# A change to a kernel

A Trainium2 kernel in raw Bass. Each change is traced through the code before it is run; then its result is given, and at the end why.

## The inputs

The reference program's inputs, by name, type and shape:

~~~text
L0_attn_a_u: float32 [1, 2048, 256]
L0_attn_a_W_in: float32 [1288, 256]
L0_attn_a_conv_w: float32 [768, 4]
L0_attn_a_conv_b: float32 [768]
L0_attn_a_dt_bias: float32 [8]
L0_attn_a_A_log: float32 [8]
L0_attn_a_Dp: float32 [8]
L0_attn_a_norm_w: float32 [512]
L0_attn_a_W_out: float32 [256, 512]
L0_attn_b_norm1_w: float32 [256]
L0_attn_b_left_W: float32 [256, 256]
L0_attn_b_left_b: float32 [256]
L0_attn_b_right_W: float32 [256, 256]
L0_attn_b_right_b: float32 [256]
L0_attn_b_conv_w: float32 [4, 256]
L0_attn_b_conv_b: float32 [256]
L0_attn_b_ga_W: float32 [256, 256]
L0_attn_b_ga_b: float32 [256]
L0_attn_b_gx_W: float32 [256, 256]
L0_attn_b_gx_b: float32 [256]
L0_attn_b_a_param: float32 [256]
L0_attn_b_out_W: float32 [256, 256]
L0_attn_b_out_b: float32 [256]
L0_attn_b_norm2_w: float32 [256]
L0_attn_b_up1_W: float32 [256, 768]
L0_attn_b_up1_b: float32 [768]
L0_attn_b_up2_W: float32 [256, 768]
L0_attn_b_up2_b: float32 [768]
L0_attn_b_down_W: float32 [768, 256]
L0_attn_b_down_b: float32 [256]
L0_ffn_router_w: float32 [256, 8]
L0_ffn_gate_w: float32 [8, 256, 512]
L0_ffn_up_w: float32 [8, 256, 512]
L0_ffn_down_w: float32 [8, 512, 256]
~~~

## The kernel

This version passes the check below. Parts that the changes do not touch are left out, as marked.

~~~python
# ... lines 1 to 4 stand in the diff
I32 = mybir.dt.int32
U32 = mybir.dt.uint32
ALU = mybir.AluOpType
ACT = mybir.ActivationFunctionType
AX = mybir.AxisListType
P = 128
TOKENS, D = 2048, 256
KD = D // P
NT = TOKENS // P
NS = NT // 2
ST = 2 * P
# ... lines 16 to 22 left out
E, FI = 8, 512
# ... lines 24 to 26 left out
MAXT = NT + E + 1
ROOM = NT + 1
START = 2
def after(n):
    return START + (max(n, 0) if isinstance(n, int) else n)
# ... lines 32 to 36 left out
class Memory:
    def __init__(self, nc, ctx):
        self.nc, self.ctx = nc, ctx
    def sb(self, name, shape, dt=F32):
        return self.ctx.enter_context(self.nc.sbuf_tensor(name, shape, dt))
    def banks(self, name):
        return [self.ctx.enter_context(self.nc.psum_tensor(f"{name}{i}", [P, 512], F32)) for i in range(8)]
    def sem(self, name):
        return self.ctx.enter_context(self.nc.semaphore(name))
class Phase(Memory):
# ... lines 47 to 49 left out
    def sem(self, name):
        self.sems.append(super().sem(name))
        return self.sems[-1]
    def loop_sem(self, name):
        self.loop_sems.append(self.sem(name))
        return self.loop_sems[-1]
    def start_loop_sems(self):
        with self.nc.Block() as block:
            for n, on in enumerate((block.sync, block.scalar, block.vector, block.tensor)):
                def _(e, n=n):
                    for s in self.loop_sems[n::4]:
                        e.sem_inc(s, START)
                on(_)
    def clear(self):
        with self.nc.Block() as block:
            for n, on in enumerate((block.sync, block.scalar, block.vector, block.tensor, block.gpsimd)):
                def _(e, n=n):
                    for s in self.sems[n::5]:
                        e.sem_clear(s)
                on(_)
def make_constants(nc, m, zeros, zeros_made, cum):
    c = {
        "ident": m.sb("ident", [P, P]),
        "tri_le": m.sb("tri_le", [P, P]),
        "tri_gt": m.sb("tri_gt", [P, P]),
        "ones": m.sb("ones", [P, P]),
        "half_neg": m.sb("half_neg", [P, 2]),
        "eps": m.sb("eps", [P, 2]),
        "prio": m.sb("prio", [P, E]),
        "room": m.sb("room", [P, E]),
        "room_less1": m.sb("room_less1", [P, E]),
        "thresh": m.sb("thresh", [P, NT]),
# ... lines 82 to 112 stand in the diff
    rank_bank = rank_bank or bank
    sb = m.sb
    stats, mv, rstd, veps = (sb(tag + n, s) for n, s in (
        ("stats", [P, 2, 6]), ("mv", [P, 2, 2]), ("rstd", [P, 2, 1]), ("veps", [P, 2, 1])))
    xs, xsT = sb(tag + "xs", [P, 2, D]), sb(tag + "xsT", [P, KD, ST])
    er, sig, eq, hot, place = (sb(tag + n, [P, 2, E]) for n in "er sig eq hot place".split())
    top, best, pos, pos_i = sb(tag + "top", [P, 2]), sb(tag + "best", [P, 2]), sb(tag + "pos", [P, 2]), sb(tag + "pos_i", [P, 2], U32)
    (stats_done, mv_done, veps_done, rstd_done, xs_done, xsT_ps, xsT_done, logit_ps, er_done, step_done, rank_ps,
     cum_done, noted, scatter_seen) = (m.loop_sem(tag + n) for n in (
         "stats_done mv_done veps_done rstd_done xs_done xsT_ps xsT_done logit_ps er_done step_done rank_ps "
         "cum_done noted scatter_seen").split())
    passed_v, passed_g, scattered = m.sem(tag + "passed_v"), m.sem(tag + "passed_g"), r["scattered"][tag]
# ... lines 125 to 135 left out
    def pe_R2(pe, s):
        pe.wait_ge(xsT_done, after(s + 1))
# ... lines 138 to 173 left out
        def step(instruction):
            n[0] += 1
            instruction.then_inc(step_done, 1)
            v.wait_ge(step_done, at(s, NR, n[0]))
# ... lines 178 to 180 left out
        step = stepper(v, s, n)
# ... lines 182 to 186 left out
        step(v.tensor_tensor(eq[:, :, :], eq[:, :, :], by_tile(c["prio"][:, :]), ALU.mult))
        step(v.tensor_reduce(best[:, :], eq[:, :, :], AX.X, ALU.max))
        v.wait_ge(cum_done, after(2 * s))
        step(v.tensor_tensor(hot[:, :, :], by_tile(c["prio"][:, :]), by_expert(best[:, :]), ALU.is_equal))
# ... lines 191 to 193 left out
    def dve_R3(v, s):
        n = [HOT]
        step = stepper(v, s, n)
        v.wait_ge(rank_ps, after(s + 1))
        step(v.tensor_tensor(place[:, :, :], rank_bank[:, 0:2 * E].rearrange("p (t e) -> p t e", e=E), by_tile(c["room_less1"][:, :]), ALU.add))
# ... lines 199 to 203 left out
        v.tensor_copy(r["pos"][:, bass.ds(2 * s, 2)], pos[:, :]).then_inc(noted, 1)
    def pool_R0(g, s):
        g.wait_ge(mv_done, at(s, 2))
        g.tensor_tensor(veps[:, :, :], mv[:, :, 1:2], c["eps"][:, :].unsqueeze(2), ALU.add).then_inc(veps_done, 1)
        g.wait_ge(veps_done, after(s + 1))
        g.wait_ge(xs_done, after(2 * s))
        g.tensor_tensor(rstd[:, :, :], veps[:, :, :], c["half_neg"][:, :].unsqueeze(2), ALU.pow).then_inc(rstd_done, 1)
    def pool_R2(g, s):
        g.wait_ge(step_done, at(s, NR, HOT))
        g.wait_ge(cum_done, after(2 * s))
        g.tensor_tensor(r["cum"][:, 1, :], r["cum"][:, 0, :], hot[:, 0, :], ALU.add).then_inc(cum_done, 1)
    def pool_R3(g, s):
        g.wait_ge(rank_ps, after(s + 1))
        g.tensor_tensor(r["cum"][:, 0, :], r["cum"][:, 1, :], hot[:, 1, :], ALU.add).then_inc(cum_done, 1)
        wait_apart(g, passed_g, step_done, at(s, NR))
        for t in range(2):
            g.indirect_dma_start(slots_in[:, :], bass.IndirectOffsetOnAxis(pos_i[:, t:t + 1], 0), xs[:, t, :],
                                 None).then_inc(scattered, 16)
    def pool_R4(g, s):
# ... lines 223 to 230 stand in the diff
        m = Phase(nc, ctx)
        sb, sem = m.sb, m.sem
# ... lines 233 to 261 left out
        win_loaded = [sem(f"win_loaded{k}") for k in range(3)]
        win_ps, win_done = sem("win_ps"), sem("win_done")
        wout_loaded, wout_ps, wout_done = sem("wout_loaded"), sem("wout_ps"), sem("wout_done")
        par_loaded, par_done, waits_passed = sem("par_loaded"), sem("par_done"), sem("waits_passed")
# ... lines 266 to 270 left out
        (xt_ps, cb_ps, D_ps, xt_done, bt_done, cbm_done, L_done, M_done, xdt_done, xw_done, xD_done, sdec_done,
         yoff_ps, z_ps, tz_done, zs_done, yd_ps, st_ps, S_done, y1_done, y2_done, y3_done, yg_done, sq_done, mse_done,
         rs_done, ygT_ps, ygT_done, out_ps, x_done) = (m.loop_sem("b_" + n) for n in (
             "xt_ps cb_ps D_ps xt_done bt_done cbm_done L_done M_done xdt_done xw_done xD_done sdec_done "
             "yoff_ps z_ps tz_done zs_done yd_ps st_ps S_done y1_done y2_done y3_done yg_done sq_done mse_done "
             "rs_done ygT_ps ygT_done out_ps x_done").split())
        NDT = 13
        R = router_stage(
            m, c, w, x, r, slots_in, "ra_", b[0],
            x_wait=lambda v, s: v.wait_ge(x_done, at(s, 2)),
            pe_wait_x=lambda pe, s: pe.wait_ge(x_done, at(s, 2) if isinstance(s, int) and s == NS - 1 else at(s, 2, 3)),
# ... lines 282 to 287 stand in the diff
            for g, (r0, r1) in enumerate(((0, 4), (4, 8), (8, 11))):
                pe.wait_ge(win_loaded[g], 16 * (1 + (g == 2)))
# ... lines 290 to 305 left out
        def pe_A1(pe, s, q):
            pe.wait_ge(x_done, after(2 * s - 2))
            pe.wait_ge(R["ranks_read"], R["ranks_read_after"](s - 3))
# ... lines 309 to 314 left out
        def pe_xbc(pe, s, q, g):
# ... lines 316 to 322 left out
            bank = b[1 + g % 2]
            for j in range(2):
                col = XBC0 + (2 * g + j) * P
# ... lines 326 to 410 left out
        def pe_tile(pe, s, q, t, first=False):
# ... lines 412 to 450 left out
        def pe_end(pe):
            pe_ygT(pe, NS - 1, 1)
            pe_out(pe, NS - 1, 1)
# ... lines 454 to 459 stand in the diff
            for i in (0, 2, 4):
                act.wait_ge(win_ps, i + 1)
# ... lines 462 to 478 left out
        def act_xbc(act, s, q, g):
# ... lines 480 to 482 left out
            bank = b[1 + g % 2][:, :].rearrange("p (j t) -> p j t", j=2)
            blk = 2 * g
            act.activation(xpre[:, blk:blk + 2, TAPS - 1:], bank, ACT.Copy).then_inc(xpre_done, 1)
# ... lines 486 to 571 left out
        def act_end(act):
            act_ygT(act, NS - 1, 1)
# ... lines 574 to 579 stand in the diff
            v.memset(r["pos_i"][:, NT:NT + 2], 0)
# ... lines 581 to 591 left out
        def dve_stats(v, s, q):
            wait_apart(v, waits_passed, rstd_done, after(s))
            for t in range(2):
                v.bn_stats(stats[:, t, :], x[:, bass.ds(2 * s + t, 1), :].rearrange("p a d -> p (a d)")).then_inc(
                    stats_done, 1)
            for t in range(2):
                wait_apart(v, waits_passed, stats_done, at(s, 2, t + 1))
                v.bn_aggr(mv[:, t, :], stats[:, t, :]).then_inc(mv_done, 1)
        def dve_xn(v, s, q):
            v.wait_ge(rstd_done, after(s + 1))
            v.wait_ge(xnT_ps, after(s))
            for t in range(2):
                v.tensor_scalar(xn[:, t, :], x[:, bass.ds(2 * s + t, 1), :].rearrange("p a d -> p (a d)"),
                                mv[:, t, 0:1], rstd[:, t, :], ALU.subtract, ALU.mult).then_inc(xn_done, 1)
        def dve_conv(v, s, q, g):
            v.wait_ge(tap0_done, at(s, 3, g + 1))
# ... lines 608 to 624 left out
        def dve_dt(v, s, q):
            vv, nv, e, den, r, z, z2, p = (dtw[:, i, :] for i in range(8))
            k = [0]
            def step(instruction):
                k[0] += 1
                instruction.then_inc(dt_step, 1)
                v.wait_ge(dt_step, at(s, NDT, k[0]))
            v.wait_ge(dt_ps, at(s, 1))
            two = lambda ap: ap.unsqueeze(1).to_broadcast([P, 2, NH])
            split = lambda ap: ap.rearrange("p (a b) -> p a b", a=2)
# ... lines 635 to 733 left out
        def dve_end(v):
            R0, R1, R2, R3 = R["dve"]
            dve_x(v, NS - 1, 1)
            R2(v, NS - 2)
# ... lines 738 to 743 stand in the diff
            g_.wait_ge(veps_done, after(s + 1))
            g_.wait_ge(xn_done, after(2 * s))
            g_.tensor_tensor(rstd[:, :, :], veps[:, :, :], c["half_neg"][:, :].unsqueeze(2), ALU.pow).then_inc(
                rstd_done, 1)
        def pool_tri(g_, s, q, tiles=(0, 1)):
# ... lines 749 to 783 left out
            g_.tensor_tensor(mse[:, :], ms[:, :], c["eps"][:, 0:1], ALU.add).then_inc(mse_done, 1)
            g_.wait_ge(mse_done, after(g + 1))
            g_.wait_ge(x_done, after(g))
            g_.tensor_tensor(rs[:, :], mse[:, :], c["half_neg"][:, 0:1], ALU.pow).then_inc(rs_done, 1)
        def pool_body(g_, s, q, ahead=True, behind=2):
# ... lines 789 to 834 left out
        with nc.Block() as block:
            @block.sync
            def _(sp):
                for g, (r0, r1) in ((1, (4, 8)), (2, (8, 10)), (0, (0, 4))):
                    sp.dma_start(win_raw[:, r0:r1, :],
                                 a["W_in"][r0 * P:r1 * P, :].rearrange("(r p) d -> p r d", p=P)).then_inc(win_loaded[g], 16)
                sp.dma_start(win_raw[0:NH, 10, :], a["W_in"][DT0:DPROJ, :]).then_inc(win_loaded[2], 16)
                sp.dma_start(wout_raw, a["W_out"].rearrange("(r p) i -> p r i", p=P)).then_inc(wout_loaded, 16)
                load_router(sp)
                for k in range(3):
                    sp.wait_ge(win_loaded[k], 16 * (1 + (k == 2)))
                sp.wait_ge(wout_loaded, 16)
                for t in range(4):
# ... lines 848 to 855 stand in the diff
            @block.scalar
            def _(act):
                act.dma_start(conv_w[:, :, :], a["conv_w"].rearrange("(r p) w -> p r w", p=P)).then_inc(par_loaded, 16)
                for dst, src in ((conv_b, "conv_b"), (norm_w, "norm_w")):
                    act.dma_start(dst[:, :], a[src].rearrange("(r p) -> p r", p=P), allow_slow_non_contiguous=True).then_inc(par_loaded, 16)
                for dst, src in ((dt_bias, "dt_bias"), (neg_a, "A_log"), (d_skip, "Dp")):
                    act.dma_start(dst[:, :], a[src].partition_broadcast(P)).then_inc(par_loaded, 16)
                for t in range(4):
                    act.dma_start(x[:, 4 * t:4 * t + 4, :], a["u"][0, 4 * t * P:(4 * t + 4) * P, :].rearrange(
                        "(r p) d -> p r d", p=P)).then_inc(x_loaded[t], 16)
                act_setup(act)
                act.wait_ge(par_done, 3)
                program(act, (act_A1, group(act_xbc, 0), group(act_xbc, 1), group(act_xbc, 2), group(act_tanh, 0),
                              group(act_tanh, 1), act_dt), act_body, act_end)
# ... lines 870 to 875 stand in the diff
                        v.wait_ge(x_loaded[t], 16)
                program(v, (dve_stats, dve_xn, group(dve_conv, 0), group(dve_conv, 1), group(dve_silu, 0), group(dve_silu, 1),
                            dve_dt, group(dve_conv, 2)), dve_body, dve_end, rest_of_x)
# ... lines 879 to 958 stand in the diff
            count = load_count(e)
            with e.Fori(1, count) as s:
                up(e, s, lambda: down(e, s - 1))
            down(e, e.value_load(small_i[0:1, 2:3], min_val=NT - 1, max_val=NT + E - 2))
        def expert_of(e, s):
            return e.value_load(table[0:1, bass.ds(s, 1)], min_val=0, max_val=E - 1)
        def sp_load(sp, s):
            sp.wait_ge(xT_ps, after(s))
            row = sp.value_load(rows[0:1, bass.ds(s, 1)], min_val=0, max_val=E * ROOM - 1)
            sp.dma_start(xin[:, :], slots_in[bass.ds(row * P, P), :]).then_inc(xin_loaded, 16)
# ... lines 969 to 1005 left out
        def act_down(act, s):
# ... lines 1007 to 1009 left out
            wait_apart(act, waits_passed_a, y_done, after(s + 1))
            act.dma_start(slots_out[bass.ds(s * P, P), :], yout[:, :]).then_inc(y_stored, 16)
# ... lines 1012 to 1018 left out
        m.start_loop_sems()
# ... lines 1020 to 1054 stand in the diff
                with sp.Fori(0, count) as s:
                    sp_load(sp, s + 2)
                stores = sp.value_load(small_i[0:1, 1:2], min_val=START + 16 * NT, max_val=START + 16 * (NT + E - 1))
                wait_apart(sp, waits_passed, y_stored, stores)
                wait_apart(sp, waits_passed, xin_loaded, stores + 32)
# ... lines 1060 to 1062 left out
    for name, rows, cols in (("left_W", D, D), ("right_W", D, D), ("ga_W", D, D), ("gx_W", D, D), ("out_W", D, D),
                             ("up1_W", D, F), ("up2_W", D, F), ("down_W", F, D)):
        w[name] = m.sb("g_" + name, [P, rows // P, cols])
# ... lines 1066 to 1068 left out
        w[name] = m.sb("g_" + name, [P, n])
# ... lines 1070 to 1073 left out
        w[name] = m.sb("g_" + name, [P, D])
# ... lines 1075 to 1088 left out
def griffin_phase(nc, c, w, experts, x, r, slots):
    ident = c["ident"]
    with ExitStack() as ctx:
        m = Phase(nc, ctx)
        sb, sem, loop_sem = m.sb, m.sem, m.loop_sem
        b = m.banks("gb")
        stats, mv, rstd, veps = (sb("g_" + n, s) for n, s in (
            ("stats", [P, 2, 6]), ("mv", [P, 2, 2]), ("rstd", [P, 2, 1]), ("veps", [P, 2, 1])))
        unit, s1, eps8 = sb("g_unit", [P, 2, 1]), sb("g_s1", [P, 2, 1]), sb("g_eps8", [P, 2])
        xl, xlb = sb("g_xl", [P, 2, D]), [sb(f"g_xlb{q}", [P, 2, D]) for q in range(2)]
# ... lines 1099 to 1105 stand in the diff
        x1, x1n, x1nT = sb("g_x1", [P, 2, D]), sb("g_x1n", [P, 2, D]), sb("g_x1nT", [P, KD, ST])
        ms, mse, s2 = sb("g_ms", [P, 2]), sb("g_mse", [P, 2]), sb("g_s2", [P, 2])
        sq = sb("g_sq", [P, 2, D], mybir.dt.bfloat16)
        gl = [sb(f"g_gl{j}", [P, ST]) for j in range(3)]
        up_banks = (b[4], b[6], b[7])
        mT = sb("g_mT", [P, KU, ST])
# ... lines 1112 to 1115 left out
        S = {n: loop_sem("g_" + n) for n in names}
# ... lines 1117 to 1119 left out
        S["gathered"] = r["gathered"]
        R = router_stage(m, c, experts, x, r, slots[0], "rg_", b[5],
# ... lines 1122 to 1127 stand in the diff
        row2 = lambda ap: ap.unsqueeze(1).to_broadcast([P, 2, D])
        def pe_transposes(pe, bank, src, done):
            for t in range(2):
                for k in range(KD):
                    last = pe.transpose(bank[:, k * ST + t * P:k * ST + (t + 1) * P], src[:, t, k * P:(k + 1) * P], ident[:, :])
# ... lines 1133 to 1139 left out
        def pe_A0(pe, s, q):
            pe.wait_ge(S["xn_done"], at(s, 2))
            pe.wait_ge(R["ranks_read"], R["ranks_read_after"](s - 3))
# ... lines 1143 to 1153 left out
        def pe_out(pe, s, q):
            pe.wait_ge(S["prod_done"], after(s + 1))
# ... lines 1156 to 1173 left out
        def pe_down(pe, s):
            pe.wait_ge(S["m_done"], at(s, KU))
            pe.wait_ge(S["x_done"], after(s))
# ... lines 1177 to 1200 left out
                R3(pe, s - 1)
        def pe_end(pe):
# ... lines 1203 to 1208 stand in the diff
            act.activation(xnT[:, :, :].rearrange("p k t -> p (k t)"), b[0][:, :], ACT.Copy).then_inc(S["xnT_done"], 1)
        def act_A1(act, s, q):
# ... lines 1211 to 1214 left out
            for j in range(KD):
                act.activation(rpre[:, j, TAPS - 1:], b[1][:, j * ST:(j + 1) * ST], ACT.Identity,
                               bias=w["right_b"][:, j:j + 1]).then_inc(S["rpre_done"], 1)
                act.activation(xcv[:, j, :], b[1][:, j * ST:(j + 1) * ST], ACT.Identity,
                               scale=w["g_conv_w"][:, TAPS - 1, j:j + 1], bias=w["tap_b"][:, j:j + 1]).then_inc(S["tap0_done"], 1)
            act.wait_ge(S["lr_ps"], at(s, 2, 2))
            act.wait_ge(S["prod_done"], after(s - 1))
            for j in range(KD):
                act.activation(left[q][:, j, :], b[2][:, j * ST:(j + 1) * ST], ACT.Gelu, bias=w["left_b"][:, j:j + 1]).then_inc(
# ... lines 1224 to 1232 left out
        def act_A3(act, s, q):
            act.wait_ge(S["gates_done"], at(s, 4, 2))
            act.wait_ge(S["scan_done"], after(s))
            act.wait_ge(S["b_done"], after(s))
# ... lines 1237 to 1253 left out
        def act_up(act, s, f0):
            for f in range(f0, f0 + KU // 2):
                act.wait_ge(S["up_ps"], at(s, KU, f + 1))
                act.wait_ge(S["m_done"], after(KU * s + f - 2))
                act.activation(gl[f % 3][:, :], up_banks[f % 3][:, 0:ST], ACT.Gelu, bias=w["up1_b"][:, f:f + 1]).then_inc(
# ... lines 1259 to 1276 left out
            if ahead > 1:
                act_A1(act, s + 2, q)
# ... lines 1279 to 1284 stand in the diff
                n[0] += 1
                instruction.then_inc(setup, 1)
                v.wait_ge(setup, n[0])
            v.memset(carry[:, :], 0.0).then_inc(S["carry_done"], 1)
# ... lines 1289 to 1306 left out
        def dve_rows(v, s, q):
            v.wait_ge(S["joined"], after(2 * s - 2))
            v.tensor_copy(now_i[q][:, :], r["pos_i"][:, bass.ds(2 * s, 2)]).then_inc(S["now_done"], 1)
            v.tensor_copy(now_p[q][:, :], r["prob"][:, bass.ds(2 * s, 2)]).then_inc(S["now_done"], 1)
# ... lines 1311 to 1318 left out
        def dve_stats(v, s, q):
# ... lines 1320 to 1322 left out
            for t in range(2):
                v.bn_stats(stats[:, t, :], x[:, bass.ds(2 * s + t, 1), :].rearrange("p a d -> p (a d)")).then_inc(
# ... lines 1325 to 1328 left out
        def dve_xl(v, s, q):
            v.wait_ge(S["norm_step"], at(s, 6, 2))
            v.wait_ge(S["xlb_done"], after(s))
            for t in range(2):
                v.tensor_scalar(xl[:, t, :], x[:, bass.ds(2 * s + t, 1), :].rearrange("p a d -> p (a d)"),
                                mv[:, t, 0:1], rstd[:, t, :], ALU.subtract, ALU.mult).then_inc(S["xl_done"], 1)
# ... lines 1335 to 1340 left out
        def dve_conv(v, s, q):
            for n, tap in enumerate((2, 1, 0)):
                for j in range(KD):
                    if n:
                        v.wait_ge(S["conv_step"], at(s, 6, 2 * n + j - 1))
                    else:
                        v.wait_ge(S["tap0_done"], at(s, 2, j + 1))
                    v.scalar_tensor_tensor(out=xcv[:, j, :], in0=rpre[:, j, tap:tap + ST], scalar=w["g_conv_w"][:, tap, j:j + 1],
                                           in1=xcv[:, j, :], op0=ALU.mult, op1=ALU.add).then_inc(S["conv_step"], 1)
            v.wait_ge(S["conv_step"], at(s, 6))
# ... lines 1351 to 1357 stand in the diff
            v.wait_ge(S["root_done"], after(s))
            v.tensor_tensor(a2[:, :, :], a[:, :, :], a[:, :, :], ALU.mult).then_inc(S["a2_done"], 1)
            v.wait_ge(S["a2_done"], after(s + 1))
            v.wait_ge(S["tl_done"], at(s, 2))
            v.scalar_tensor_tensor(out=a2[:, :, :], in0=a2[:, :, :], scalar=1.0, in1=tl[:, :, :], op0=ALU.add,
                                   op1=ALU.mult).then_inc(S["q_done"], 1)
        def dve_scan(v, s, q):
            v.wait_ge(S["root_done"], after(s + 1))
            v.tensor_tensor(u[:, :, :], u[:, :, :], tl[:, :, :], ALU.mult).then_inc(S["b_done"], 1)
# ... lines 1367 to 1379 stand in the diff
            v.wait_ge(S["xadd_done"], after(s))
            v.tensor_tensor(x1[:, :, :].rearrange("p t d -> p (t d)"), b[5][:, :], xlb[q][:, :, :].rearrange("p t d -> p (t d)"),
# ... lines 1382 to 1394 left out
        def dve_x(v, s):
            v.wait_ge(S["down_ps"], after(s + 1))
            v.wait_ge(S["xadd_done"], after(s + 1))
            v.tensor_tensor(xt2(s).rearrange("p t d -> p (t d)"), b[3][:, :], xt2(s).rearrange("p t d -> p (t d)"),
                            ALU.add).then_inc(S["x_done"], 1)
# ... lines 1400 to 1427 left out
                R3(v, s - 1)
        def dve_end(v):
# ... lines 1430 to 1435 stand in the diff
                g.indirect_dma_start(gx[q][:, t, :], None, slots[1][:, :],
                                     bass.IndirectOffsetOnAxis(now_i[q][:, t:t + 1], 0)).then_inc(S["gathered"][q], 16)
        def pool_norm(g, s, q):
            half_neg = c["half_neg"][:, :].unsqueeze(2)
# ... lines 1440 to 1457 left out
        def pool_s2(g, s):
# ... lines 1459 to 1462 left out
            g.tensor_tensor(s2[:, :], mse[:, :], c["half_neg"][:, :], ALU.pow).then_inc(S["s2_done"], 1)
# ... lines 1464 to 1484 left out
        def program(e, stage_1, stage_2, body, end):
# ... lines 1486 to 1492 left out
            for s in range(NS - 3, NS):
                body(e, s, s % 2, min(2, NS - 1 - s), True)
            end(e)
        def all_of(*pieces):
            def run(*args):
                for piece in pieces:
                    piece(*args)
# ... lines 1500 to 1505 stand in the diff
            @block.scalar
            def _(act):
                act.wait_ge(setup, 1)
                act.activation(soft[:, 2, :], soft[:, 1, :], ACT.Exp).then_inc(exp_done, 1)
                act.wait_ge(setup, N_SETUP)
                program(act, all_of(act_A0, act_A1), all_of(act_A2, act_A3, act_root), act_body, act_end)
            @block.vector
            def _(v):
                dve_rows(v, 0, 0)
                dve_setup(v)
                program(v, all_of(dve_stats, dve_xl, dve_xn), all_of(dve_conv, dve_q, dve_scan), dve_body, dve_end)
                v.wait_ge(R["noted"], after(3 * NS))
            @block.gpsimd
            def _(g):
                g.memset(eps8[:, :], 1e-8).then_inc(eps_made, 1)
                g.wait_ge(eps_made, 1)
                pool_gather(g, 0, 0)
                program(g, all_of(lambda e, s, q: pool_gather(e, s + 1, 1 - q), pool_norm, pool_biases), lambda *_: None,
                        pool_body, pool_end)
                g.wait_ge(S["gathered"][0], 16 * NS + 32)
# ... lines 1526 to 1530 left out
_PARTS.update({n: "L0_attn_b_" + n for n in (
    "norm1_w left_W left_b right_W right_b ga_W ga_b gx_W gx_b a_param out_W out_b norm2_w up1_W up1_b up2_W up2_b "
    "down_W down_b").split()})
def build(nc, a, out):
    with ExitStack() as ctx:
        m = Memory(nc, ctx)
        x = m.sb("x", [P, NT, D])
        x_loaded = [m.sem(f"x_loaded{t}") for t in range(4)]
# ... lines 1539 to 1544 stand in the diff
        c["zeros"] = zeros
        w = {"router": m.sb("router", [P, KD, E]), "gate": m.sb("gate", [P, E, KD, FI]), "up": m.sb("up", [P, E, KD, FI]),
             "down": m.sb("down", [P, E, KF, D]), "loaded": [m.sem(f"experts_loaded{k}") for k in range(4)]}
        slots = [nc.dram_tensor(n, (k * P, D), F32).ap() for n, k in (("slots_in", E * ROOM), ("slots_out", MAXT))]
        def load_experts(sp):
            sp.dma_start(slots[1].rearrange("(t p) d -> p t d", p=P), zeros[:, :].unsqueeze(1).to_broadcast([P, MAXT, D])).then_inc(
                slots_zeroed, 16)
            for k, name in enumerate(("gate", "up", "down")):
                sp.dma_start(w[name][:, :, :, :], a[name].rearrange("e (k p) f -> p e k f", p=P)).then_inc(w["loaded"][k + 1], 16)
        def load_router(sp):
            sp.dma_start(w["router"][:, :, :], a["router"].rearrange("(k p) e -> p k e", p=P)).then_inc(w["loaded"][0], 16)
        mamba_phase(nc, a, c, w, x, r, slots[0], x_loaded, load_router, load_experts)
        gw, loads = griffin_weights(nc, m, a)
        griffin_loaded = m.sem("griffin_loaded")
        def load_griffin(sp):
            for dst, src in loads:
                sp.dma_start(dst, src, allow_slow_non_contiguous=True).then_inc(griffin_loaded, 16)
        griffin_prepared = m.sem("griffin_prepared")
# ... lines 1563 to 1568 left out
def finish(nc, m, x, r, slots_out, out):
    gx = m.sb("gx", [P, NT, D])
    gathered, joined, stored = r["gathered_last"], m.sem("joined"), m.sem("stored")
    with nc.Block() as block:
        @block.gpsimd
        def _(g):
            for t in range(NT):
                g.indirect_dma_start(gx[:, t, :], None, slots_out[:, :],
                                     bass.IndirectOffsetOnAxis(r["pos_i"][:, t:t + 1], 0)).then_inc(gathered[t // 2], 16)
        @block.vector
        def _(v):
            for t in range(NT):
                v.wait_ge(gathered[t // 2], 32)
                v.scalar_tensor_tensor(out=x[:, t, :], in0=gx[:, t, :], scalar=r["prob"][:, t:t + 1], in1=x[:, t, :],
                                       op0=ALU.mult, op1=ALU.add).then_inc(joined, 1)
        @block.sync
        def _(sp):
            for s in range(NS):
                sp.wait_ge(joined, 2 * s + 2)
                sp.dma_start(out[0, s * ST:(s + 1) * ST, :].rearrange("(r p) d -> p r d", p=P),
                             x[:, 2 * s:2 * s + 2, :]).then_inc(stored, 16)
            sp.wait_ge(stored, 16 * NS)
# ... lines 1591 to 1605 left out
~~~

## The check

Each version is built for the chip and then run in the instruction-level simulator with its race detector on. The run must end, and the outputs must be finite and agree with the reference within bounds. A version can fail by a data race, a semaphore race, a deadlock, NaN or inf, wrong values, a read of memory that it has not written, or a refusal by the build. The simulator fills memory that was never written with NaN and refuses most reads of bytes that still belong to an earlier tile.

## Change 1, to the kernel above

~~~diff
--- before.py
+++ after.py
@@ -1,4 +1,5 @@
 from contextlib import ExitStack
+import numpy as np
 import concourse.bass as bass
 from concourse import mybir
 F32 = mybir.dt.float32
@@ -82,31 +83,30 @@
         "tile_no": m.sb("tile_no", [P, MAXT]),
     }
     ready, filled = m.sem("const_ready"), m.sem("const_filled")
-    with nc.Block() as block:
-        @block.gpsimd
-        def _(g):
-            g.memset(c["ident"][:, :], 0.0).then_inc(filled, 1)
-            for name in ("tri_le", "tri_gt"):
-                g.memset(c[name][:, :], 1.0).then_inc(filled, 1)
-            g.memset(c["ones"][:, :], 1.0)
-            g.memset(c["half_neg"][:, :], -0.5)
-            g.memset(c["eps"][:, :], 1e-5)
-            g.memset(zeros[:, :], 0.0).then_inc(zeros_made, 1)
-            g.memset(cum[:, :, :], 0.0)
-            for n in range(E):
-                g.memset(c["prio"][:, n:n + 1], float(E - n))
-                g.memset(c["room"][:, n:n + 1], float(n * ROOM * P))
-                g.memset(c["room_less1"][:, n:n + 1], float(n * ROOM * P - 1))
-            for t in range(NT):
-                g.memset(c["thresh"][:, t:t + 1], float(t * P))
-            for t in range(MAXT):
-                g.memset(c["tile_no"][:, t:t + 1], float(t))
-            g.wait_ge(filled, 3)
-            for name, op, row, col, fill in (("ident", ALU.not_equal, 1, -1, 1.0), ("tri_le", ALU.is_ge, -1, 1, 0.0),
-                                             ("tri_gt", ALU.is_gt, 1, -1, 0.0)):
-                g.affine_select(out=c[name][:, :], in_=c[name][:, :], compare_op=op, fill=fill, base=0,
-                                pattern=[[col, P]], channel_multiplier=row).then_inc(ready, 1)
-            g.wait_ge(ready, 3)
+    def fill(g):
+        g.memset(zeros[:, :], 0.0).then_inc(zeros_made, 1)
+        g.memset(c["ident"][:, :], 0.0).then_inc(filled, 1)
+        for name in ("tri_le", "tri_gt"):
+            g.memset(c[name][:, :], 1.0).then_inc(filled, 1)
+        g.memset(c["ones"][:, :], 1.0)
+        g.memset(c["half_neg"][:, :], -0.5)
+        g.memset(c["eps"][:, :], 1e-5)
+        g.memset(cum[:, :, :], 0.0)
+        for n in range(E):
+            g.memset(c["prio"][:, n:n + 1], float(E - n))
+            g.memset(c["room"][:, n:n + 1], float(n * ROOM * P))
+            g.memset(c["room_less1"][:, n:n + 1], float(n * ROOM * P - 1))
+        for t in range(NT):
+            g.memset(c["thresh"][:, t:t + 1], float(t * P))
+        for t in range(MAXT):
+            g.memset(c["tile_no"][:, t:t + 1], float(t))
+        g.wait_ge(filled, 3)
+        for name, op, row, col, fill in (("ident", ALU.not_equal, 1, -1, 1.0), ("tri_le", ALU.is_ge, -1, 1, 0.0),
+                                         ("tri_gt", ALU.is_gt, 1, -1, 0.0)):
+            g.affine_select(out=c[name][:, :], in_=c[name][:, :], compare_op=op, fill=fill, base=0,
+                            pattern=[[col, P]], channel_multiplier=row).then_inc(ready, 1)
+        g.wait_ge(ready, 3)
+    c["fill"], c["ready"] = fill, ready
     return c
 def router_stage(m, c, w, x, r, slots_in, tag, bank, x_wait, pe_wait_x, pe_wait_rank, rank_bank=None):
     ident, tri_le, ones = c["ident"], c["tri_le"], c["ones"]
@@ -223,8 +223,59 @@
         g.wait_ge(scattered, 32 * s + 32)
         g.sem_inc(scatter_seen, 1)
     return {"pe": (pe_R1, pe_R2, pe_R3), "act": (act_R1, act_R2), "dve": (dve_R0, dve_R1, dve_R2, dve_R3),
-            "pool": (pool_R0, pool_R2, pool_R3, pool_R4), "rows_read": xsT_done, "logits_read": er_done, "ranks_read": step_done,
+            "pool": (pool_R0, pool_R2, pool_R3, pool_R4), "rows_read": xsT_done, "cum_done": cum_done,
+            "scratch": xsT[:, :, :].rearrange("p k t -> p (k t)"), "logits_read": er_done, "ranks_read": step_done,
             "ranks_read_after": lambda s: after(NR * s), "noted": noted}
+def group_stage(m, c, r, R, slots_in, tag, bank, pe_wait_bank):
+    scratch, used = R["scratch"], [0]
+    def room(*shape):
+        n = int(np.prod(shape))
+        ap = scratch[:, used[0]:used[0] + n]
+        used[0] += n
+        return ap.rearrange("p (a b) -> p a b", b=shape[1]) if len(shape) == 2 else ap
+    over, past = room(E, NT), room(MAXT, E)
+    counts, spare, last, tile, expert, skip = room(E), room(E), room(1), room(MAXT), room(MAXT), room(MAXT)
+    need, ends, table, rows, small_i, tails = (r[n] for n in "need ends table rows small_i tails".split())
+    counts_ps, group_step = m.sem(tag + "counts_ps"), m.sem(tag + "group_step")
+    NTAILS, NGROUP = 2, 14
+    wide = lambda ap, k: ap.unsqueeze(2).to_broadcast([P, E, k])
+    rep = lambda ap, k: ap.unsqueeze(1).to_broadcast([P, k, E])
+    def pe_group(pe):
+        pe.wait_ge(R["cum_done"], after(2 * NS))
+        pe_wait_bank(pe)
+        pe.matmul(bank[:, 0:E], c["ones"][:, :], r["cum"][:, 0, :], start=True, stop=True).then_inc(counts_ps, 1)
+    def dve_group(v):
+        n = [0]
+        def step(instruction):
+            n[0] += 1
+            instruction.then_inc(group_step, 1)
+            v.wait_ge(group_step, n[0])
+        v.wait_ge(counts_ps, 1)
+        step(v.tensor_copy(counts, bank[:, 0:E]))
+        step(v.tensor_tensor(tails[:, :], counts[0:1, :], c["room"][0:1, :], ALU.add))
+        assert n[0] == NTAILS
+        step(v.tensor_tensor(over, wide(counts, NT), c["thresh"][:, :].unsqueeze(1).to_broadcast([P, E, NT]), ALU.is_gt))
+        step(v.tensor_reduce(need[:, :], over, AX.X, ALU.add))
+        step(v.tensor_tensor_scan(ends[:, :], c["ones"][:, 0:E], need[:, :], 0.0, ALU.mult, ALU.add))
+        step(v.tensor_scalar(spare, need[:, :], -1.0, float(ROOM), ALU.mult, ALU.add))
+        step(v.tensor_scalar(last, ends[:, E - 1:E], -1.0, None, ALU.add))
+        step(v.tensor_scalar(tile, c["tile_no"][:, :], last, None, ALU.min))
+        step(v.tensor_tensor(past, tile.unsqueeze(2).to_broadcast([P, MAXT, E]), rep(ends[:, :], MAXT), ALU.is_ge))
+        step(v.tensor_reduce(expert, past, AX.X, ALU.add))
+        step(v.tensor_tensor(past, past, rep(spare, MAXT), ALU.mult))
+        step(v.tensor_reduce(skip, past, AX.X, ALU.add))
+        v.tensor_copy(table[:, :], expert[0:1, :])
+        v.tensor_copy(small_i[:, 0:1], ends[0:1, E - 1:E])
+        v.tensor_copy(small_i[:, 2:3], last[0:1, :])
+        step(v.tensor_tensor(rows[:, :], skip[0:1, :], tile[0:1, :], ALU.add))
+        step(v.tensor_scalar(small_i[:, 1:2], ends[0:1, E - 1:E], 16.0, float(START), ALU.mult, ALU.add))
+        assert n[0] == NGROUP, n[0]
+    def fill_tails(q, first):
+        q.wait_ge(group_step, NTAILS)
+        for e in range(first, E, 2):
+            tail = q.value_load(tails[0:1, e:e + 1], min_val=e * ROOM * P, max_val=e * ROOM * P + TOKENS)
+            q.dma_start(slots_in[bass.ds(tail, P), :], c["zeros"][:, :]).then_inc(r["tails_zeroed"][tag], 16)
+    return pe_group, dve_group, fill_tails
 def mamba_phase(nc, a, c, w, x, r, slots_in, x_loaded, load_router, prefetch):
     ident, tri_le, tri_gt, ones = c["ident"], c["tri_le"], c["tri_gt"], c["ones"]
     with ExitStack() as ctx:
@@ -282,6 +333,8 @@
             pe_wait_rank=lambda pe, s: pe.wait_ge(*(
                 (x_done, at(s, 2) if s == NS - 1 else at(s, 2, 4)) if isinstance(s, int) and s > NS - 4 else
                 (xnT_done, after(s + 4)))))
+        pe_group, dve_group, fill_tails = group_stage(m, c, r, R, slots_in, "ra_", b[1],
+                                                      lambda pe: pe.wait_ge(tap0_done, after(3 * NS)))
         def heads(ap, n):
             return ap.unsqueeze(2).to_broadcast([P, NH, n])
         def pe_setup(pe):
@@ -454,6 +507,7 @@
             R["pe"][2](pe, NS - 2)
             for piece in R["pe"]:
                 piece(pe, NS - 1)
+            pe_group(pe)
         def act_setup(act):
             act.wait_ge(par_loaded, 16 * 6)
             act.activation(neg_a[:, :], neg_a[:, :], ACT.Exp).then_inc(par_done, 1)
@@ -574,6 +628,7 @@
             act_sq(act, NS - 1, 1)
             for piece in R["act"]:
                 piece(act, NS - 1)
+            fill_tails(act, 1)
         def dve_setup(v):
             v.memset(state[:, :], 0.0).then_inc(S_done, 1)
             v.memset(r["prob"][:, NT:NT + 2], 0.0)
@@ -738,6 +793,7 @@
             R3(v, NS - 2)
             for piece in R["dve"]:
                 piece(v, NS - 1)
+            dve_group(v)
         def pool_A1(g_, s, q):
             g_.wait_ge(mv_done, at(s, 2))
             g_.tensor_tensor(veps[:, :, :], mv[:, :, 1:2], c["eps"][:, :].unsqueeze(2), ALU.add).then_inc(veps_done, 1)
@@ -848,8 +904,10 @@
                     sp.wait_ge(x_loaded[t], 16)
                 sp.wait_ge(par_loaded, 16 * 6)
                 prefetch(sp)
+                fill_tails(sp, 0)
             @block.tensor
             def _(pe):
+                pe.wait_ge(c["ready"], 3)
                 pe_setup(pe)
                 pe.wait_ge(w["loaded"][0], 16)
                 program(pe, (pe_A1, group(pe_xbc, 0), group(pe_xbc, 1), group(pe_xbc, 2), pe_dt), pe_body, pe_end)
@@ -870,6 +928,7 @@
             @block.vector
             def _(v):
                 dve_setup(v)
+                v.wait_ge(c["ready"], 3)
                 v.wait_ge(x_loaded[0], 16)
                 def rest_of_x():
                     for t in range(1, 4):
@@ -879,80 +938,41 @@
                 v.wait_ge(R["noted"], after(3 * NS))
             @block.gpsimd
             def _(g_):
+                c["fill"](g_)
                 g_.wait_ge(par_loaded, 16 * 6)
                 program(g_, (pool_A1, pool_tri), pool_body, pool_end)
         m.clear()
 def moe_phase(nc, c, w, slots, slots_zeroed, x, r, rows_from, tag, prefetch, prepare):
-    ident, ones, zeros = c["ident"], c["ones"], c["zeros"]
+    ident = c["ident"]
     slots_in, slots_out = slots
     with ExitStack() as ctx:
         m = Phase(nc, ctx)
         sb, sem, loop_sem = m.sb, m.sem, m.loop_sem
         b = m.banks(tag + "b")
-        over, delta3 = sb(tag + "over", [P, E, NT]), sb(tag + "delta3", [P, NT, E])
-        counts, need, spare, ends, first, delta = (sb(tag + n, [P, E]) for n in "counts need spare ends first delta".split())
-        last, tile, past = sb(tag + "last", [P, 1]), sb(tag + "tile", [P, MAXT]), sb(tag + "past", [P, MAXT, E])
-        expert, skip = sb(tag + "expert", [P, MAXT]), sb(tag + "skip", [P, MAXT])
+        delta3, first, delta = sb(tag + "delta3", [P, NT, E]), sb(tag + "first", [P, E]), sb(tag + "delta", [P, E])
         pos = sb(tag + "pos", [P, NT])
-        table, rows = sb(tag + "table", [1, MAXT], I32), sb(tag + "rows", [1, MAXT], I32)
-        tails = sb(tag + "tails", [1, E], I32)
-        small_i = sb(tag + "small_i", [1, 3], I32)
+        table, rows, small_i = r["table"], r["rows"], r["small_i"]
         xin, xT = sb(tag + "xin", [P, D]), sb(tag + "xT", [P, KD, P])
         sg, h, yout = (sb(tag + n, [P, s]) for n, s in (("sg", FI), ("h", FI), ("y", D)))
         hT = sb(tag + "hT", [P, KF, P])
-        counts_ps, group_step, loose_step, tails_zeroed, waits_passed, waits_passed_a = (sem(tag + n) for n in "counts_ps group_step loose_step tails_zeroed waits_passed waits_passed_a".split())
+        loose_step, waits_passed, waits_passed_a = (sem(tag + n) for n in "loose_step waits_passed waits_passed_a".split())
         xin_loaded, y_stored = loop_sem(tag + "xin_loaded"), loop_sem(tag + "y_stored")
         xT_ps, xT_done, gu_ps, sg_done, h_done, hT_ps, hT_done, y_ps, y_done = (
             loop_sem(tag + n) for n in "xT_ps xT_done gu_ps sg_done h_done hT_ps hT_done y_ps y_done".split())
-        NTAILS, NGROUP = 2, 14
-        def dve_group(v):
-            n = [0]
-            def step(instruction):
-                n[0] += 1
-                instruction.then_inc(group_step, 1)
-                v.wait_ge(group_step, n[0])
-            wide = lambda ap, k: ap.unsqueeze(2).to_broadcast([P, E, k])
-            rep = lambda ap, k: ap.unsqueeze(1).to_broadcast([P, k, E])
-            v.wait_ge(counts_ps, 1)
-            step(v.tensor_copy(counts[:, :], b[7][:, 0:E]))
-            step(v.tensor_tensor(tails[:, :], counts[0:1, :], c["room"][0:1, :], ALU.add))
-            assert n[0] == NTAILS
-            step(v.tensor_tensor(over[:, :, :], wide(counts[:, :], NT), c["thresh"][:, :].unsqueeze(1).to_broadcast([P, E, NT]), ALU.is_gt))
-            step(v.tensor_reduce(need[:, :], over[:, :, :], AX.X, ALU.add))
-            step(v.tensor_tensor_scan(ends[:, :], ones[:, 0:E], need[:, :], 0.0, ALU.mult, ALU.add))
-            step(v.tensor_scalar(spare[:, :], need[:, :], -1.0, float(ROOM), ALU.mult, ALU.add))
-            step(v.tensor_scalar(last[:, :], ends[:, E - 1:E], -1.0, None, ALU.add))
-            step(v.tensor_scalar(tile[:, :], c["tile_no"][:, :], last[:, 0:1], None, ALU.min))
-            step(v.tensor_tensor(past[:, :, :], tile[:, :].unsqueeze(2).to_broadcast([P, MAXT, E]), rep(ends[:, :], MAXT), ALU.is_ge))
-            step(v.tensor_reduce(expert[:, :], past[:, :, :], AX.X, ALU.add))
-            step(v.tensor_tensor(past[:, :, :], past[:, :, :], rep(spare[:, :], MAXT), ALU.mult))
-            step(v.tensor_reduce(skip[:, :], past[:, :, :], AX.X, ALU.add))
-            v.tensor_copy(table[:, :], expert[0:1, :])
-            v.tensor_copy(small_i[:, 0:1], ends[0:1, E - 1:E])
-            v.tensor_copy(small_i[:, 2:3], last[0:1, :])
-            step(v.tensor_tensor(rows[:, :], skip[0:1, :], tile[0:1, :], ALU.add))
-            step(v.tensor_scalar(small_i[:, 1:2], ends[0:1, E - 1:E], 16.0, float(START), ALU.mult, ALU.add))
-            assert n[0] == NGROUP, n[0]
         def dve_rows_out(v):
             n = [0]
             def step(instruction):
                 n[0] += 1
                 instruction.then_inc(loose_step, 1)
                 v.wait_ge(loose_step, n[0])
-            step(v.tensor_tensor(first[:, :], ends[:, :], need[:, :], ALU.subtract))
+            step(v.tensor_tensor(first[:, :], r["ends"][:, :], r["need"][:, :], ALU.subtract))
             step(v.scalar_tensor_tensor(out=delta[:, :], in0=first[:, :], scalar=float(P), in1=c["room"][:, :],
                                         op0=ALU.mult, op1=ALU.subtract))
             step(v.tensor_tensor(delta3[:, :, :], r["onehot"][:, :, :], delta[:, :].unsqueeze(1).to_broadcast([P, NT, E]), ALU.mult))
             step(v.tensor_reduce(pos[:, :], delta3[:, :, :], AX.X, ALU.add))
             step(v.tensor_tensor(pos[:, :], pos[:, :], r["pos"][:, 0:NT], ALU.add))
             step(v.tensor_copy(r["pos_i"][:, 0:NT], pos[:, :]))
-        def fill_tails(q, first):
-            q.wait_ge(group_step, NTAILS)
-            for e in range(first, E, 2):
-                tail = q.value_load(tails[0:1, e:e + 1], min_val=e * ROOM * P, max_val=e * ROOM * P + TOKENS)
-                q.dma_start(slots_in[bass.ds(tail, P), :], zeros[:, :]).then_inc(tails_zeroed, 16)
         def load_count(e):
-            e.wait_ge(group_step, NGROUP)
             return e.value_load(small_i[0:1, 0:1], min_val=NT, max_val=NT + E - 1)
         def tiles(e, up, down):
             up(e, 0)
@@ -1020,35 +1040,29 @@
         with nc.Block() as block:
             @block.tensor
             def _(pe):
-                pe.matmul(b[7][:, 0:E], ones[:, :], r["cum"][:, 0, :], start=True, stop=True).then_inc(counts_ps, 1)
                 for s in w["loaded"][1:]:
                     pe.wait_ge(s, 16)
-                pe.wait_ge(group_step, NGROUP)
                 pe_x(pe, 0)
                 tiles(pe, pe_up, pe_down)
             @block.scalar
             def _(act):
                 act.activation(sg[:, 0:1], c["eps"][:, 0:1], ACT.Silu)
-                fill_tails(act, 1)
                 act.wait_ge(slots_zeroed, 16)
                 act_x(act, 0)
                 tiles(act, act_up, act_down)
             @block.vector
             def _(v):
-                dve_group(v)
                 dve_rows_out(v)
                 tiles(v, dve_up, lambda *_: None)
             @block.gpsimd
             def _(g):
-                g.wait_ge(counts_ps, 1)
                 g.memset(r["cum"][:, :, :], 0.0)
                 prepare(g)
             @block.sync
             def _(sp):
-                fill_tails(sp, 0)
                 count = load_count(sp)
                 sp.wait_ge(r["scattered"][rows_from], 32 * NS)
-                sp.wait_ge(tails_zeroed, 16 * E)
+                sp.wait_ge(r["tails_zeroed"][rows_from], 16 * E)
                 sp_load(sp, 0)
                 sp_load(sp, 1)
                 prefetch(sp)
@@ -1099,7 +1113,7 @@
         xn, xnT = sb("g_xn", [P, 2, D]), sb("g_xnT", [P, KD, ST])
         left = [sb(f"g_left{q}", [P, KD, ST]) for q in range(2)]
         rpre, xcv = sb("g_rpre", [P, KD, TAPS - 1 + ST]), sb("g_xcv", [P, KD, ST])
-        tr, ti, a, tl, a2, u, hs = (sb("g_" + n, [P, KD, ST]) for n in "tr ti a tl a2 u hs".split())
+        tr, ti, a, tl, a2, u = (sb("g_" + n, [P, KD, ST]) for n in "tr ti a tl a2 u".split())
         carry = sb("g_carry", [P, KD])
         prod = [sb(f"g_prod{q}", [P, KD, ST]) for q in range(2)]
         sp4, sp4n, soft = sb("g_sp4", [P, KD]), sb("g_sp4n", [P, KD]), sb("g_soft", [P, 8, KD])
@@ -1122,6 +1136,8 @@
                          x_wait=lambda v, s: v.wait_ge(S["x_done"], after(s + 1)),
                          pe_wait_x=lambda pe, s: None,
                          pe_wait_rank=lambda pe, s: None, rank_bank=b[0])
+        pe_group, dve_group, fill_tails = group_stage(m, c, r, R, slots[0], "rg_", b[3],
+                                                      lambda pe: pe.wait_ge(S["x_done"], after(NS)))
         setup, exp_done, eps_made, passed_v, passed_g = (sem("g_" + n) for n in "setup exp_done eps_made passed_v passed_g".split())
         N_SETUP = 13
         xt2 = lambda s: x[:, bass.ds(2 * s, 2), :]
@@ -1203,6 +1219,7 @@
             pe_down(pe, NS - 1)
             for piece in R["pe"]:
                 piece(pe, NS - 1)
+            pe_group(pe)
         def act_A0(act, s, q):
             act.wait_ge(S["xnT_ps"], after(s + 1))
             act.wait_ge(S["lr_ps"], after(2 * s))
@@ -1279,6 +1296,7 @@
         def act_end(act):
             for piece in R["act"]:
                 piece(act, NS - 1)
+            fill_tails(act, 1)
         def dve_setup(v):
             n = [0]
             def step(instruction):
@@ -1351,7 +1369,8 @@
             v.tensor_copy(rpre[:, :, 0:TAPS - 1], rpre[:, :, ST:ST + TAPS - 1]).then_inc(S["halo_done"], 1)
         def dve_q(v, s, q):
             v.wait_ge(S["gates_done"], at(s, 4))
-            v.wait_ge(S["b_done"], after(s))
+            v.wait_ge(S["carry_done"], after(s + 1))
+            v.wait_ge(S["prod_done"], after(s))
             v.scalar_tensor_tensor(out=u[:, :, :], in0=ti[:, :, :], scalar=1.0, in1=xcv[:, :, :], op0=ALU.add,
                                    op1=ALU.mult).then_inc(S["u_done"], 1)
             v.wait_ge(S["a_done"], at(s, 2))
@@ -1367,13 +1386,13 @@
             v.wait_ge(S["b_done"], after(s + 1))
             v.wait_ge(S["carry_done"], after(s + 1))
             for j in range(KD):
-                last = v.tensor_tensor_scan(hs[:, j, :], a[:, j, :], u[:, j, :], carry[:, j:j + 1], ALU.mult, ALU.add)
+                last = v.tensor_tensor_scan(u[:, j, :], a[:, j, :], u[:, j, :], carry[:, j:j + 1], ALU.mult, ALU.add)
             last.then_inc(S["scan_done"], 1)
             v.wait_ge(S["scan_done"], after(s + 1))
             v.wait_ge(S["left_done"], at(s, 2))
             v.wait_ge(S["out_ps"], after(s - 1))
-            v.tensor_tensor(prod[q][:, :, :], left[q][:, :, :], hs[:, :, :], ALU.mult).then_inc(S["prod_done"], 1)
-            v.tensor_copy(carry[:, :], hs[:, :, ST - 1]).then_inc(S["carry_done"], 1)
+            v.tensor_tensor(prod[q][:, :, :], left[q][:, :, :], u[:, :, :], ALU.mult).then_inc(S["prod_done"], 1)
+            v.tensor_copy(carry[:, :], u[:, :, ST - 1]).then_inc(S["carry_done"], 1)
         def dve_x1(v, s, q):
             v.wait_ge(S["out_ps"], after(s + 1))
             v.wait_ge(S["xlb_done"], after(s + 1))
@@ -1430,6 +1449,7 @@
             dve_x(v, NS - 1)
             for piece in R["dve"]:
                 piece(v, NS - 1)
+            dve_group(v)
         def pool_gather(g, s, q):
             wait_apart(g, passed_g, S["now_done"], at(s, 2))
             for t in range(2):
@@ -1500,6 +1520,9 @@
             return run
         m.start_loop_sems()
         with nc.Block() as block:
+            @block.sync
+            def _(sp):
+                fill_tails(sp, 0)
             @block.tensor
             def _(pe):
                 program(pe, all_of(pe_A0, pe_A1), pe_A2, pe_body, pe_end)
@@ -1539,6 +1562,9 @@
         zeros, zeros_made, slots_zeroed = m.sb("zeros", [P, D]), m.sem("zeros_made"), m.sem("slots_zeroed")
         r = {"prob": m.sb("prob", [P, NT + 2]), "onehot": m.sb("onehot", [P, NT, E]), "pos": m.sb("pos", [P, NT]),
              "pos_i": m.sb("pos_i", [P, NT + 2], U32), "cum": m.sb("cum", [P, 2, E]),
+             "need": m.sb("need", [P, E]), "ends": m.sb("ends", [P, E]), "table": m.sb("table", [1, MAXT], I32),
+             "rows": m.sb("rows", [1, MAXT], I32), "small_i": m.sb("small_i", [1, 3], I32), "tails": m.sb("tails", [1, E], I32),
+             "tails_zeroed": {tag: m.sem(tag + "tails_zeroed") for tag in ("ra_", "rg_")},
              "scattered": {tag: m.sem(tag + "scattered") for tag in ("ra_", "rg_")},
              "gathered": [m.sem(f"gathered{q}") for q in range(2)], "gathered_last": [m.sem(f"gathered_last{s}") for s in range(NS)]}
         c = make_constants(nc, m, zeros, zeros_made, r["cum"])
~~~

### Trace

1. The diff, hunk by hunk.
 - Import of numpy.
 - `make_constants` loses its `nc.Block()`. The memsets become `fill(g)`, with `zeros` first, returned as `c["fill"]`, along with `c["ready"]`.
 - `router_stage` also returns `cum_done` and `xsT` as `"scratch"`.
 - New `group_stage`: scratch views, `counts_ps`, `group_step`, `pe_group`, `dve_group`, `fill_tails`.
 - Mamba: `group_stage` on `b[1]`; `pe_group`, `dve_group`, `fill_tails(act, 1)` and `fill_tails(sp, 0)` at the stream ends. PE and DVE wait `c["ready"]` 3; GpSimd calls `c["fill"](g_)`.
 - `moe_phase`: grouping removed, with the `group_step`, `counts_ps` and local `tails_zeroed` waits; tables come from `r`.
 - Griffin: `hs` removed, the scan writes `u`; `dve_q` waits `carry_done` and `prod_done`; `group_stage` on `b[3]`; a sync stream added.
 - `build`: new `r` tensors and `tails_zeroed` semaphores.

2. Scratch size. `xsT` is [128, 2, 256], so 512 fp32 per partition. `over` takes 8*16 = 128 and `past` 25*8 = 200, making 328. `counts` 8, `spare` 8, `last` 1, and `tile`, `expert`, `skip` 25 each add 92. The total is 420, below 512. The two 2-D rooms rearrange to [P, 8, 16] and [P, 25, 8], as their operands require.

3. Step counts in `dve_group`. Copy and tails give 2, matching `NTAILS`. Then over, need, ends, spare, last, tile, past, expert, past, skip make 12, and rows and small_i[1] make 14. `NGROUP` is 14, so the asserts hold. Operands are SBUF except `bank[:, 0:E]`, a single PSUM input to a DVE copy, which is legal.

4. Does `dve_group` overwrite `xsT` while PE still reads it? `v.wait_ge(counts_ps, 1)` precedes the first scratch write. `pe_group` is issued after all of `R["pe"]` for NS - 1. The Trainium skill's tensor engine page states that MATMULs start and complete in program order, so the last reads of `xsT` are over. ScalarE's writes came before `xsT_done`, which `pe_R2` waits for.

5. PSUM bank of the counts matmul. In mamba it is `b[1]`, guarded by `tap0_done` at `after(3 * NS)`, one increment per xbc group on 8 trips. Bank 1 serves groups 0 and 2; the remaining readers are in omitted lines. In griffin it is `b[3]`, guarded by `x_done` at `after(NS)`; `dve_x` reads `b[3]` and increments it, so the last reader is finished. `cum_done` at `after(16)` covers both adds on all 8 trips.

6. Griffin's `u` as scan output. Is `u` overwritten by `dve_q(s)` before the product and carry of s - 1 read it? `carry_done` starts at START and gets 1 from the memset in `dve_setup`, then 1 per scan. For s = 0, `after(1)` = 3 is met by the memset. For s = 4, it needs 7 = 2 + 1 + 4, met after scan 3. For s = 7, it needs 10, met after scan 6. `prod_done` at `after(s)` counts the products likewise. The scan then reads and writes `u` at the same elements behind `b_done`, and the product waits `scan_done`. This place closes.

7. Tails. `tails[0, e]` = counts + 2176*e, and 128 rows from there end by 2176*(e+1) because counts ≤ 2048. Four DMAs from each queue increment by 16, making 128 = 16 * E, which the moe sync stream awaits through `r["tails_zeroed"][rows_from]`. The queue waits `group_step` 2 before `value_load`. Each tag has its own semaphore, used in one phase.

8. Moe reads `small_i`, `table`, `rows`, `ends` and `need` with no wait of its own. Their writers sit in the preceding phase's block, and `m.clear()` with further blocks comes between. The old passing code likewise relied on a block's end for its constants.

9. The constants, now filled inside mamba's main block. PE waits `ready` 3 before `pe_setup`. DVE waits `ready` 3 after `dve_setup`; part of `dve_setup` is omitted, and its printed memsets write other tensors. GpSimd waits `ready` 3 itself. Scalar's printed start uses parameters only, and its `fill_tails` follows `group_step`, which descends from DVE's wait.

10. Sync remains: does it read a constant? `prefetch(sp)` is `load_experts`, whose first instruction is `sp.dma_start(slots[1]..., zeros[:, :].unsqueeze(1).to_broadcast([P, MAXT, D]))`. It reads all 256 columns of `zeros`. The writer is `g.memset(zeros[:, :], 0.0).then_inc(zeros_made, 1)`, now the first GpSimd instruction in the same block.

11. Waits ahead of that DMA on sync: `win_loaded[0]` 16, `[1]` 16, `[2]` 32, `wout_loaded` 16, `x_loaded[0..3]` 16 each, `par_loaded` 96. The win and wout DMAs are issued by sync. The x and parameter DMAs are issued at the head of the scalar stream, before any wait there. None descends from a GpSimd instruction. `load_experts` is printed whole with no `zeros_made` wait, and the sync stream is printed whole up to `prefetch(sp)`. No printed line waits on `zeros_made` at all.

12. Could the old order survive elsewhere? Before, the memset sat in `make_constants`'s own block, finished before mamba's blocks began. That block is gone. `start_loop_sems` runs before the main block, hence before the memset too. Putting `zeros` first makes it likely to land early in time, but gives no order. The Trainium skill's overview states that engines are parallel and synchronise only through semaphores, and that unsynced concurrent access to one memory is a hazard. The write by GpSimd and the read by the sync DMA are unordered. `fill_tails(sp, 0)` is ordered through `group_step`, but comes after.

13. Weighing. Space, step counts, scratch reuse and the in-place scan hold on the printed lines. The unordered pair on `zeros` exists on every schedule and is met early, in the mamba phase. In time the memset probably finishes long before the x loads, so NaN or unwritten bytes are less likely than a race detector report. The forecast is a data race between GpSimd's memset of `zeros` and the sync DMA that zeroes `slots_out`.

Verdict before the run: it fails with a data race (chance of passing: 7 in 100).

### Result

The version failed with a data race.

~~~text
RaceCondition: Single-core race (core 0)
READ(zeros) without proper synchronization with prior op WRITE(zeros) which is Pool instruction #5, but this READ is only synchronized with Pool instructions through #4. The current op is SDMA packets on HWDGE queue of SP (qSPDynamicHW) engines 0,1,2,3,4,5,6,7,8,9,10,11,12,13,14,15 (#6 on engine 0).
Prior Instruction I-3429 :  PL Memset out=[dt.float32@zeros_set:[[256, 128], [1, 256]]] mode=Const constant=0  update:S[zeros_made]++1
Current Instruction I-156 :  SP DMACopy wait:S[par_loaded]>=96 out=[dt.float32@slots_out_set:[[256, 128], [32768, 25], [1, 256]]] in=[dt.float32@zeros_set:[[256, 128], [0, 25], [1, 256]]] queue=qSPDynamicHW mode=Copy oob_is_err=True cce_op=AluOpType.bypass single_packet=False ant_dge_precooked=True  update:S[slots_zeroed]+=16
~~~

## Trying a fix

Step 11 found it. I-156 is the `slots_out` DMA in `load_experts`; I-3429, Pool #5, is the `zeros` memset. The DMA's `par_loaded` >= 96 orders Pool only through #4, so the issuing queue must wait for `zeros_made` to reach 1.

~~~diff
--- before.py
+++ after.py
@@ -1574,4 +1574,5 @@
         slots = [nc.dram_tensor(n, (k * P, D), F32).ap() for n, k in (("slots_in", E * ROOM), ("slots_out", MAXT))]
         def load_experts(sp):
+            sp.wait_ge(zeros_made, 1)
             sp.dma_start(slots[1].rearrange("(t p) d -> p t d", p=P), zeros[:, :].unsqueeze(1).to_broadcast([P, MAXT, D])).then_inc(
                 slots_zeroed, 16)
~~~

The memset's completion increment now precedes the DMA's read of `zeros`. GpSimd issues that memset before any wait, so the new wait cannot deadlock, and it adds no space or count. The tail DMAs read `zeros` behind `group_step`, which descends from `ready`. The remaining risk is a hidden second fault: a constant read early in left-out setup lines, a bank 1 reader, or the regrouped tails and scratch. That risk is moderate. Chance of passing: 80 in 100.

The patched version passed the check.

The run confirms that the wait ends the reported race and that the rest of change 1 passes this check; the patched version was not run on a chip. The patch cures the fault. It gives up only the chance of sync issuing `load_experts` before the memset completes. The cause misplaces one thing: "`par_loaded` >= 96 orders Pool only through #4", yet no GpSimd instruction raises `par_loaded`, and the scalar DMAs that do are issued before any wait there, so the wait itself adds no order on Pool. The forecast's named risks in left-out lines were guesses. The printed code shows no other place to mend.

## Why change 1 failed

The Trainium skill's overview gives the rule: engines synchronize only through semaphores, and unsynced concurrent access is a hazard. Before the change, the end of the separate `nc.Block()` in `make_constants` stood between the memset and every reader.

A chip has no order there either, so `slots_out` could be filled from bytes not yet zeroed. The memset stands first in its stream and the loads take microseconds, so actual harm is likely rare; not run.

The trace in hindsight. The trace's forecast was right, and the cause is the one reported. Steps 10 to 12 decided it: the reader in `load_experts`, the list of waits on sync without a GpSimd ancestor, and the lost block end. One remark is false: step 7 says that each tag's `tails_zeroed` semaphore is used in one phase, but `fill_tails` raises it in the mamba or Griffin phase and the sync stream of `moe_phase` awaits it in the next. The slip does not touch the verdict.

The recounts hold: scratch 328 + 92 = 420 of 512, 2 + 10 + 2 = 14 group steps, `carry_done` 3, 7 and 10, and 8 tail DMAs making 128.

Step 5 (last readers of `b[1]`) and step 9 (rest of `dve_setup` and the scalar setup) rested on left-out lines, as did step 12's placing of `start_loop_sems` in mamba. The patched version passed with only the wait added, so scratch, banks, `u` and the tails raised no failure in the simulator. The trace named no second fault, and the run showed none.

To carry over. When initialization moves from its own block into one shared with its users, list every reader of each initialized buffer in that block, including DMA sources inside callbacks such as `prefetch`, and find for each a semaphore wait, its own or an earlier one that it is ordered after, that descends from the write, or, for a reader on the engine that computed it, an explicit drain after the write. Readers in later blocks are still ordered by the block's end where the initialization is compute, as these memsets are. Placing the write first in its engine's stream orders nothing on another engine.
